# A change to a kernel

A Trainium2 kernel in raw Bass. Each change is traced through the code before it is run; then its result is given, and at the end why.

## The inputs

From the reference program:

~~~python
kernel_name = 'mk_gnn_resnorm_d4_gnn_r8_a627c1'
~~~

The reference program's inputs, by name, type and shape:

~~~text
x: float32 [6250, 48]
src: int32 [206250]
dst: int32 [206250]
edge_attr_40: float32 [206250, 40]
edge_type_8: int32 [206250]
edge_weight: float32 [206250]
edge_weight1: float32 [206250, 1]
node_type_119: int32 [6250]
node_vec: float32 [6250]
L0_gnn_weight1: float32 [8, 48, 48]
L0_gnn_weight2: float32 [8, 48, 48]
L0_gnn_bias1: float32 [48]
L0_gnn_bias2: float32 [48]
L3_gnn_W1: float32 [48, 40]
L3_gnn_b1: float32 [48]
L3_gnn_W2: float32 [48, 48]
L3_gnn_b2: float32 [48]
L3_gnn_emb: float32 [119, 32]
L3_gnn_adaptW: float32 [32, 32]
L3_gnn_gamma: float32 [48]
L3_gnn_beta: float32 [48]
~~~

## The kernel

This version passes the check below. Parts that the changes do not touch are left out, as marked.

~~~python
from contextlib import ExitStack
import numpy as np
import concourse.bass as bass
from concourse import mybir
F32 = mybir.dt.float32
BF16 = mybir.dt.bfloat16
I32 = mybir.dt.int32
I16 = mybir.dt.int16
U16 = mybir.dt.uint16
U8 = mybir.dt.uint8
F8 = mybir.dt.float8e4
ALU = mybir.AluOpType
ACT = mybir.ActivationFunctionType
AX_X = mybir.AxisListType.X
# ... lines 15 to 17 left out
P = 128
N_NODES, FEAT, N_EDGES = 6250, 48, 206250
RELS, ATTR, EMB = 8, 40, 32
N_BUCKETS = -(-N_NODES // P)
SLOTS = N_BUCKETS + 1
NODES = SLOTS * P
PAD_NODE = N_BUCKETS * P - 1
assert PAD_NODE >= N_NODES
TILES_IN = -(-N_EDGES // P)
GROUP = 8
GROUPS = -(-(TILES_IN + N_BUCKETS) // GROUP)
TILES = GROUPS * GROUP
QUAD = 4
QUADS_IN = TILES_IN // QUAD
QUADS = TILES // QUAD
assert QUADS_IN * QUAD == TILES_IN
BANK = 512
ACC_W = 50
PER_BANK = BANK // ACC_W
ACC_BANKS = SLOTS // PER_BANK
assert ACC_BANKS * PER_BANK == SLOTS
REC = 52
R_CW, R_LO, R_DST = FEAT, FEAT + 1, FEAT + 2
META = 4
HALF = P // 2
QH = QUAD * P // 2
M_LO, M_IDX, M_SRC, M_NORM = range(META)
# ... lines 45 to 56 left out
TCH = TILES // 4
R_LD, R_EX = R_CW, FEAT + 3
PARTS = 3
XW = PARTS * FEAT + PARTS
H2W = FEAT + EMB
EJ = EMB + 1
# ... lines 63 to 66 left out
TRIO = 3
# ... lines 68 to 74 left out
FROM = [max(0, (t - DRIFT) * N_NODES // N_EDGES) for t in range(TILES_IN)]
WIDE = [min(N_BUCKETS - 1, (t + DRIFT) * N_NODES // N_EDGES) - FROM[t] + 1 for t in range(TILES_IN)]
FROM += [N_BUCKETS - 1] * (-TILES_IN % GROUP)
WIDE += [1] * (-TILES_IN % GROUP)
assert min(WIDE) == 1 and max(WIDE) == SPAN
# ... lines 80 to 82 left out
assert len(RUNS) <= SLOTS
EW = FEAT + 1
# ... lines 85 to 88 left out
ICH = TILES_IN // 4
# ... lines 90 to 95 left out
def build(nc, A):
    with ExitStack() as ctx:
# ... lines 98 to 115 left out
        ident = sb("ident", [P, P])
        before = sb("before", [P, P])
# ... lines 118 to 159 left out
        assert 4 * TILES_IN >= SLOTS * P
# ... lines 161 to 179 left out
        V = VQ[:, 0:SLOTS * FEAT].rearrange("p (b w) -> p b w", w=FEAT)
# ... lines 181 to 190 left out
        W = WX[:, 0:2 * QUAD * SPAN * P].rearrange("p (s j n) -> p s j n", s=2, j=QUAD)
# ... lines 192 to 195 left out
        assert XT_SLOTS * P + H2_SLOTS * RELS * H2W <= RING * GROUP * X3_W
        dst_t = ex[:, :, :, :].rearrange("p s j n -> p (s j n)")[:, 0:BLOCKS_IN * P].bitcast(I32)
        ohT_e = ex[:, :, :, :].rearrange("p s j n -> p (s j n)").bitcast(BF16).rearrange("p (s h n) -> p s h n", s=2, h=SPAN)
        lo_16 = rb[:, :, :].rearrange("p s n -> p (s n)")[:, 0:BLOCKS_IN * P]
        h1 = W[0:2 * FEAT, :, :, :].rearrange("p s j n -> p (s j n)") \
            .rearrange("p (s q n) -> p s q n", s=2, q=PAIRS)
        W_g = W[:, :, :, :].rearrange("p s j (h n) -> p s (j h) n", n=P)
        hot = row_dst[:, 0:QUAD * SPAN * P].bitcast(BF16).rearrange("p (s j n) -> p s j n", s=2, j=QUAD)
        hot_lo = sb("hot_lo", [P, 2, QUAD, P], BF16)
        hi_hot = sb("hi_hot", [P, 2, QUAD, SLOTS], BF16)
        hi_hot_8 = hi_hot[:, :, :, :].rearrange("p s j n -> p (s j n)").bitcast(mybir.dt.float8e3)
        place_8 = hot_lo[:, :, :, :].rearrange("p s j n -> p (s j n)").rearrange("p (n j) -> p n j", j=GROUP)
        lo_b = mj_t[:, TILES_IN - TILES_IN // 2:TILES_IN].bitcast(BF16)
        assert TILES_IN % 2 == 0
        hot_w = WX[:, 0:2 * QUAD * SPAN * P].bitcast(BF16).rearrange("p (s h n j) -> p s h n j", s=2, h=SPAN, j=GROUP)
        parts_w = row_src[:, 0:4 * GROUP * FEAT].bitcast(F32).rearrange("p (s i j w) -> p s i j w", s=2, i=2, j=GROUP)
        parts_h = row_src[:, 0:4 * GROUP * FEAT].bitcast(BF16) \
            .rearrange("p (s i j w k) -> p s i j w k", s=2, i=2, j=GROUP, k=2)[:, :, :, :, :, 1]
        ring_h = ring[:, :, :, :].bitcast(BF16)[:, :, :, 1:2 * FEAT:2]
        free = meta_a[:, :, :].rearrange("p t w -> p (t w)")
        attr = free[:, 0:4 * QH].rearrange("p (s n) -> p s n", s=2)
        sT = free[:, 4 * QH:6 * QH].rearrange("p (s n) -> p s n", s=2)
        rec = free[:, 3072:3072 + RECS * QUAD * REC].rearrange("p (s j w) -> p s j w", s=RECS, j=QUAD)
        rec_i = rec.bitcast(I32)
        ex_t = row_dst[:, :].bitcast(F32)
        embs0 = VQ[:, 0:SLOTS * 2 * EMB].rearrange("p (b w) -> p b w", w=2 * EMB)
        ej_f = VQ[:, SLOTS * 2 * EMB:SLOTS * 2 * EMB + SLOTS * EJ].rearrange("p (b w) -> p b w", w=EJ)
        norm_c = VQ[:, 0:TILES_IN]
        max_c = norm_c
        dst_c = VQ[:, TILES_IN:2 * TILES_IN + 2].bitcast(I32)
        new_c = VQ[:, 2 * TILES_IN + 2:3 * TILES_IN + 3]
        max_t = VQ[:, TILES:TILES + BLOCKS_IN * P].rearrange("p (b n) -> p b n", n=P)
        c_hot = VQ[:, 2 * TILES:2 * TILES + 2 * GROUP * SLOTS].bitcast(BF16) \
            .rearrange("p (s k n j) -> p s k n j", s=2, k=2, j=GROUP)
        started = free[0:N_BUCKETS, 0:TILES]
        bt = free[:, TILES:2 * TILES]
        tens = free[:, 2 * TILES:3 * TILES]
        bt_i = free[:, 3 * TILES:4 * TILES].bitcast(I32)
        tile_hot = free[0:SLOTS, 0:TILES // 2].bitcast(BF16)[:, 0:TILES_IN + 1]
        ge_lt = free[0:SLOTS, TILES // 2:TILES // 2 + P].bitcast(BF16)
        cell_end = free[0:SLOTS, TILES // 2 + P:TILES // 2 + 3 * P].bitcast(BF16).rearrange("p (s n) -> p s n", s=2)
        cell_n = free[0:SLOTS, TILES // 2 + 3 * P:TILES // 2 + 3 * P + SLOTS]
        cell_s = free[0:SLOTS, TILES // 2 + 4 * P:TILES // 2 + 4 * P + 8]
# ... lines 239 to 244 stand in the diff
        big_h = big[:, :].bitcast(BF16)
        lo_s = big_h[:, 0:CTILES]
        lo_d = big_h[:, CTILES + 1:2 * CTILES + 1]
        ex_d = big[:, CTILES + 1:2 * CTILES + 1]
        XP = WX[:, 0:SLOTS * XW // 2].bitcast(BF16).rearrange("p (b w) -> p b w", w=XW)
        cell_in = ring_f[:, 0:2 * PER_SRC * META].rearrange("p (s t w) -> p s t w", s=2, w=META)
        cell_8 = ring_f[0:PER_SRC, 2 * PER_SRC * META:2 * PER_SRC * META + P].bitcast(U8) \
            .rearrange("p (s k n) -> p s k n", s=2, k=2)
        rb_8 = rb[:, :, :].rearrange("p s n -> p (s n)").bitcast(U8)[:, 0:6 * SG * P].rearrange("p (s n) -> p s n", s=6)
        cell_t = hot_lo[0:PER_SRC, :, :, :].rearrange("p s j n -> p (s j n)").bitcast(F32) \
            .rearrange("p (s n k) -> p s n k", s=2, k=2)
        TURNED = 1
        OWN_STEEP = 2.0 ** 16
        ALONE = SG - TURNED
        own_bias = ex_d[:, 0:TURNED * SGROUPS].rearrange("p (n j) -> p n j", j=TURNED)
        ohS_8 = hi_hot_8[:, 0:3 * TURNED * P].rearrange("p (s j n) -> p s j n", s=3, j=TURNED)
        cell_of = big[:, 2 * CTILES + 1:2 * CTILES + 1 + -(-CTILES // 2)].bitcast(BF16)[:, 0:CTILES]
        XP1 = XP.rearrange("p b (i w) -> p b i w", i=PARTS)
        XQ = until_sorted[:, 0:SLOTS * XW // 2].bitcast(BF16).rearrange("p (b w) -> p b w", w=XW)
        assert 2 * CTILES + 1 + -(-CTILES // 2) <= 4 * TILES_IN
        lo_k = at_table[:, 0:8 * PER_SRC].bitcast(F32).rearrange("p (s j) -> p s j", s=8)
        ohK_n = dst_i[:, 0:SG * P].bitcast(BF16).rearrange("p (s j n) -> p s j n", s=2, j=SG)
        blk_slots = [at_table[:, 8 * PER_SRC + i * SG * P // 4:8 * PER_SRC + (i + 1) * SG * P // 4].bitcast(U8) for i in range(3)] \
            + [rb[:, :, :].rearrange("p s n -> p (s n)").bitcast(U8)[:, i * SG * P:(i + 1) * SG * P] for i in range(3, 6)]
        STORES = len(blk_slots)
        assert 8 * PER_SRC + 3 * SG * P // 4 <= TILES and SG * P <= TILES_IN
        red = sb("red", [P, 2, QUAD, SPAN])
        carry = sb("carry", [P, 2])
        ps = ctx.enter_context(nc.psum_tensor("ps", [P, 8 * BANK], F32))
        def bank(i, n=BANK, parts=P, at=0):
            return ps[0:parts, i * BANK + at:i * BANK + at + n]
# ... lines 276 to 298 left out
        s_flagin, s_flagp, FLAG_FROM = s_b0in, s_b0, 2
# ... lines 300 to 310 left out
        s_lo, s_low = sem("s_lo"), sem("s_low")
# ... lines 312 to 354 left out
        s_bc = sem("s_bc")
        s_bcc = sem("s_bcc")
        s_ex = sem("s_ex")
        s_sq = sem("s_sq")
        s_sr = sem("s_sr")
        s_recl = [sem(f"s_recl{i}") for i in range(3)]
        s_dinv = sem("s_dinv")
        s_prod = sem("s_prod")
        s_oh = sem("s_oh")
        s_ohp = sem("s_ohp")
        s_ohT = sem("s_ohT")
        s_ei = sem("s_ei")
        s_eir = sem("s_eir")
        s_out = sem("s_out")
        s_oha, s_abs = sem("s_oha"), sem("s_abs")
        s_ohs, s_ng, s_blk, s_nr, s_nacc, s_xp, s_rest, s_lop, s_lop2 = (
            s_mval, s_mT, s_red, s_diag, s_bc, s_bcc, s_prod, s_ohp, s_ohT)
        s_pool, s_xq, s_vs, s_mean, s_dev, s_rstd = s_ei, s_eir, s_maxd, s_ytab, s_recl[0], s_recl[1]
        s_scaled, s_late = s_bt[1], s_end[1]
        s_own, s_owned = [s_hit[1], s_scan[1]], s_step[1]
        s_ohs2 = s_cmp[1]
        s_early, s_relc, s_emb3 = s_degh, s_mask, s_m2
        s_blke, BLKE = s_h1p, CHUNKS
        s_bcv, BCV = s_h1, SLOTS
        s_bca, BCA = s_h2p, SLOTS
        s_blkw = s_rowl = s_h2w + [s_tot[1], s_pre[1], s_nt[1]]
        BLKW = [16 * len(range(i, SLOTS, H2_SLOTS)) for i in range(H2_SLOTS)] + [0, 0, 0]
# ... lines 382 to 387 stand in the diff
        asks = []
        PLAN_AT = 78
        CELL_FROM = 8
        PIECES = 4 * N_BUCKETS
        COUNT_AT = [PLAN_AT + 1 + c * (GROUPS_IN - 10 - PLAN_AT) // PIECES for c in range(PIECES)]
        CELL_AT = [CELL_FROM + k * (PLAN_AT - CELL_FROM) // GROUPS_IN for k in range(GROUPS_IN)]
        EMB_AHEAD = 3
        def embs_in(n):
            c = n // CHUNK
            return (s_embg, s_emb2, s_emb3)[c % EMB_AHEAD], 16 * CHUNK * (c // EMB_AHEAD + 1)
        EMBS_0, EMBS_2 = (16 * CHUNK * len(range(i, CHUNKS, EMB_AHEAD)) for i in (0, 2))
        assert CHUNK * CHUNKS == SLOTS
        EARLY, REL_CONSTS = 3, 6
        PREP_FROM = 8
        B0_AT, FLAG_AT, FORM_AT = (6, 8), 11, 15
        LO_AT = 9
        def counted_at(g):
            return [c for c in range(PIECES) if COUNT_AT[c] == g]
        def cells_at(g):
            return [k for k in range(GROUPS_IN) if CELL_AT[k] == g]
        def tiles_of(k):
            return range(k * GROUP, min((k + 1) * GROUP, TILES_IN))
        assert max(COUNT_AT) < GROUPS_IN - 6 and max(CELL_AT) < PLAN_AT
        MAX_AT = 12
        COS_AT = max(COUNT_AT) + 1 + 21 // 3
        assert COS_AT < GROUPS_IN
        FIRST_NORM_AT = 4
        NORM_AT = FIRST_NORM_AT + 7
# ... lines 416 to 443 left out
        assert STORES == 6
# ... lines 445 to 468 left out
        assert 5 * SUPER * P <= 4 * TILES_IN and LOADS_AHEAD == 6
# ... lines 470 to 489 left out
        assert PLACES > QUADS_IN + ROWS_LAG
        BEHIND = [n for n in range(SGROUPS) if STEP_AT[n + 1] >= QUADS_IN]
        EARLY_LOADS_AT, EARLY_STORES = QUADS_IN + ROWS_LAG + 2, 120
        assert (17 * PER_SRC + PER_SRC - 1) // SG < EARLY_STORES and (2 * LOADS_AHEAD * PER_SRC) // SG < EARLY_STORES
# ... lines 494 to 499 left out
        assert COUNTED == list(range(REDUCED, SGROUPS)) and SUMMED * PER_SRC <= REDUCED * SG and SUMMED_AT < STEP_AT[REDUCED]
# ... lines 501 to 507 left out
        GIVE_BANKS = (6, 2)
# ... lines 509 to 531 left out
        assert blk_at + 6 * blk_w // 4 + 2 * blk_w <= TILES * META
        place_ps = bank(7, P)
        gate_at = 6 * QH
        gate_n = free[:, gate_at:gate_at + 4 * SG * REC].rearrange("p (s j w) -> p s j w", s=4, j=SG)
        assert gate_at + 4 * SG * REC <= 4736
# ... lines 537 to 541 left out
        assert msg_at + part_w <= RING * GROUP * X3_W and part_w <= SLOTS * FEAT and rows_at + 2 * part_w <= TILES * META
# ... lines 543 to 550 left out
        elu = free[:, gate_at:gate_at + SUPER * FEAT].rearrange("p (b w) -> p b w", w=FEAT)
        assert LATE[1] - LATE[0] <= SUPER and gate_at + SUPER * FEAT <= 3072
# ... lines 553 to 564 left out
        def _(sp):
# ... lines 566 to 568 left out
            def row_load(g):
# ... lines 570 to 573 left out
                sp.dma_start(rb[:, g % 3, 0:GROUP * P],
                             lo_rows[g * GROUP:(g + 1) * GROUP, :].rearrange("(a t) n -> a (t n)", a=1)
                             .to_broadcast([P, GROUP * P])).then_inc(s_rowe[g % 3], 16)
# ... lines 577 to 582 left out
            early(ident[:, :], A["const"][0])
# ... lines 584 to 609 left out
            sp.dma_start(fix_from, A["fix_from"].to_broadcast([P, TILES_IN])).then_inc(s_edges, 16)
# ... lines 611 to 620 left out
            def late_consts():
# ... lines 622 to 627 left out
                const(rb2[:, :], A["bias2"].rearrange("(a b) -> a b", a=1).to_broadcast([P, FEAT]))
                const(gamma[:, :], A["gamma"].rearrange("(a b) -> a b", a=1).to_broadcast([P, FEAT]))
                const(beta[:, :], A["beta"].rearrange("(a b) -> a b", a=1).to_broadcast([P, FEAT]))
# ... lines 631 to 633 left out
            assert n_const[0] == N_FIRST
            for c in range(CHUNKS):
# ... lines 636 to 640 left out
                if c == LO_AT:
                    sp.wait_ge(s_lo, 1)
# ... lines 643 to 648 left out
            assert n_const[0] == N_CONSTS
# ... lines 650 to 655 left out
            for g in range(3, GROUPS_IN):
                row_load(g)
                if g - 3 < INITS:
                    gs = slice((g - 3) * RGROUPS // INITS, (g - 2) * RGROUPS // INITS)
                    sp.dma_start(dv[:, gs, :], default[:, None, :].to_broadcast([P, gs.stop - gs.start, GROUP * REC])) \
# ... lines 661 to 704 left out
            def rows_load(n):
# ... lines 706 to 714 left out
                sp.dma_start(rb_8[:, n % 3, :], src_rows[n * SG:(n + 1) * SG, :].rearrange("(a t) n -> a (t n)", a=1)
                             .to_broadcast([P, SG * P])).then_inc(s_rowd[n % 3], 16)
# ... lines 717 to 772 left out
            assert early_loads == LOADS_AHEAD
# ... lines 774 to 781 left out
            def last_rows_load(n):
# ... lines 783 to 785 left out
                sp.dma_start(rb_8[:, n % STORES, :], dst_rows[n * SG:(n + 1) * SG, :].rearrange("(a t) n -> a (t n)", a=1)
                             .to_broadcast([P, SG * P])).then_inc(s_rowl[n % STORES], 16)
# ... lines 788 to 806 left out
            for i, c in enumerate(ENDS_ORDER):
# ... lines 808 to 815 left out
        def _(pool):
# ... lines 817 to 829 left out
            with pool.If(pool.value_load(flag[0:1, 0:1], min_val=0, max_val=1)):
                for h in halves:
                    pool.dma_start(by_dst_v[:, h, :], default_meta[:, None, :].to_broadcast([P, GROUPS // 2, GROUP * META])) \
# ... lines 833 to 925 left out
            with pool.If(pool.value_load(far[0:1, 1:2], min_val=0, max_val=1)):
# ... lines 927 to 946 left out
                for a, b in list(zip(STARTS, CHUNK_ENDS))[1:]:
                    if a == LATE[0]:
                        pool.wait_ge(s_late, 1)
                    link(pool.tensor_tensor(V[:, a:b, :], X[:, a:b, :], dinv[:, a:b][:, :, None].to_broadcast([P, b - a, FEAT]),
                                            ALU.mult))
                    split_chunk(V[:, a:b, :], Q[:, a:b, :], XP, a, b, s_scaled)
                for k in (1, 2):
                    for c, (a, b) in enumerate(zip(STARTS, CHUNK_ENDS)):
                        v, q, x = V[:, a:b, :], Q[:, a:b, :], X[:, a:b, :]
                        by = lambda s: s[:, a:b][:, :, None].to_broadcast([P, b - a, FEAT])
# ... lines 957 to 985 left out
        def _(pe):
            pe.wait_ge(s_early, 16 * EARLY)
            pe.matmul(bank(7, EMB), embT[:, :], adaptT[:, :], start=True, stop=True).then_inc(s_embp, 1)
            pe.transpose(bank(7, EMB, at=64), embT[:, :], ident[0:EMB, 0:EMB]).then_inc(s_embp, 1)
            def relation_in(c):
# ... lines 991 to 993 left out
                for q in range(PAIRS):
                    for i in range(CHUNK):
                        rows = slice(i * HALF, i * HALF + FEAT)
                        mm = pe.matmul(bank(H1_BANKS[c % 2][i], P, 2 * FEAT, q * P), rw1[rows, q, :],
                                       xT[rows, c % XT_SLOTS, :], start=True, stop=True)
                mm.then_inc(s_h1p, 1)
            def relation_out(c):
                for i in range(CHUNK):
# ... lines 1002 to 1007 left out
                    for q in range(PAIRS):
                        mm = pe.matmul(bank(7 if n % 2 else 4, 2 * FEAT, P, q * 2 * FEAT),
                                       h1[:, c % 2, q, i * P:(i + 1) * P], rw2[:, q, :], start=True, stop=True)
                    mm.then_inc(s_h2p, 1)
            def first_buckets(u):
                pe.wait_ge(s_b0in, u + 1)
                for i in range(2):
                    mm = pe.matmul(bank(i, ICH), first[:, :], count[:, (2 * u + i) * ICH:(2 * u + i + 1) * ICH],
                                   start=True, stop=True)
                mm.then_inc(s_b0, 1)
            pe.wait_ge(s_relc, 16 * REL_CONSTS)
            relation_in(0)
            for c in range(CHUNKS):
# ... lines 1021 to 1027 left out
                if c == FLAG_AT:
                    pe.wait_ge(s_flagin, FLAG_FROM + 1)
                    pe.matmul(bank(0, 1), ones[:, :], faults[:, 0:1], start=True, stop=True).then_inc(s_flagp, 1)
                if c == FORM_AT:
                    pe.wait_ge(s_flagin, FLAG_FROM + 2)
                    pe.matmul(bank(1, 2), ones[:, :], faults[:, 0:6:5], start=True, stop=True).then_inc(s_flagp, 1)
# ... lines 1034 to 1079 left out
            def sum_quads(k, g, width, between=None):
# ... lines 1081 to 1087 left out
                    pe.wait_ge(s_rown, gg + 1)
                for i in range(2):
                    pe.wait_ge(s_w, 2 * gg + i + 1)
                    for j in range(QUAD):
                        t = i * QUAD + j
                        for h, regs in enumerate((here, after)):
                            mm = pe.matmul(ps[:, bass.ds(regs[t], width)], W[:, i, j, h * P:(h + 1) * P],
                                           ring[:, gg % RING, t, 0:width], start=False, stop=False,
                                           skip_group_check=True)
                    mm.then_inc(s_used, 1)
                    if between and i == 0:
                        between(1)
            def sum_group(k, g, width, rhs, weights, slots):
                gg = k * GROUPS + g
                regs = offsets(PE_ONLY, AT_SRC, g * GROUP, GROUP)
                pe.wait_ge(s_gat[gg % RING], 16 * GROUP * (gg // RING + 1))
                pe.wait_ge(s_w, 2 * gg + 2)
                for j in range(GROUP):
                    mm = pe.matmul(ps[:, bass.ds(regs[j], width)], weights[:, gg % slots, j, :], rhs(gg, j),
                                   start=False, stop=False, skip_group_check=True)
                mm.then_inc(s_used, 2)
            def degree(q):
                pe.wait_ge(s_degh, 16 * EARLY + q + 1)
                for j in range(QUAD):
                    mm = pe.matmul(bank(2, SLOTS), hot_lo[:, q % 2, j, :], hi_hot[:, q % 2, j, :],
                                   start=(q == 0 and j == 0), stop=(q == QUADS_IN - 1 and j == QUAD - 1))
                mm.then_inc(s_deg, 1)
# ... lines 1115 to 1124 stand in the diff
                else:
                    pe.wait_ge(s_maxl, 32)
                for b in range(4 * i, min(4 * i + 4, BLOCKS_IN)):
                    n = min(P, TILES_IN - b * P)
                    mm = pe.transpose(bank(6, n, at=(b % 4) * P), max_t[0:n, b, :], ident[0:n, 0:n])
                mm.then_inc(s_maxT, 1)
            def edge_terms(g):
                def terms(i):
                    if i > 0:
                        return
                    pe.wait_ge(s_ohe, g + 1)
                    if g >= 1:
                        pe.wait_ge(s_ejr, g)
                    for j, T in enumerate(tiles_of(g)):
                        last = (WIDE[T] - 1, PARTS - 1)
                        for h in range(WIDE[T]):
                            for k in range(PARTS):
                                at = (FROM[T] + h) * EJ_W + k * EJ
                                mm = pe.matmul(bank(7, EJ, at=j * EJ), ohT_e[:, g % 2, h, j * P:(j + 1) * P],
                                               ej_p[:, at:at + EJ], start=(h == k == 0), stop=((h, k) == last))
                    mm.then_inc(s_ej, 1)
                return terms
            def sum_fixed(g, between):
                between(0)
                pe.wait_ge(s_w, 2 * g + 2)
                for j, T in enumerate(tiles_of(g)):
                    for h in range(WIDE[T]):
                        for rows in (ring_h[:, g % RING, j, :], parts_h[:, g % 2, 0, j, :], parts_h[:, g % 2, 1, j, :]):
                            mm = pe.matmul(acc_of(FROM[T] + h, FEAT), hot_w[:, g % 2, h, :, j], rows,
                                           start=False, stop=False, skip_group_check=True)
                mm.then_inc(s_used, 2)
            def first_layer(fixed):
                zero_acc()
                for g in range(GROUPS_IN):
                    if fixed:
                        sum_fixed(g, edge_terms(g))
                    else:
                        sum_quads(0, g, FEAT, edge_terms(g))
                    if MAX_AT <= g < MAX_AT + 4:
                        max_blocks(g - MAX_AT)
                    for k in cells_at(g):
                        cell_count(k)
# ... lines 1167 to 1172 stand in the diff
            pe.wait_ge(s_epi, 1)
            with pe.If(pe.value_load(form[0:1, 0:1], min_val=0, max_val=1)):
                first_layer(False)
            with pe.If(pe.value_load(form[0:1, 1:2], min_val=0, max_val=1)):
                first_layer(True)
            pe.wait_ge(s_fault, 1)
            pe.matmul(bank(6, 6), ones[:, :], faults[:, :], start=True, stop=True).then_inc(s_faultp, 1)
            def hidden(q, loaded):
                c = q // 2
                if q % 2 == 0:
                    pe.wait_ge(loaded[c % 2], 32 * (c // 2 + 1))
                if q >= 1:
                    pe.wait_ge(s_s, q)
                at = (q % 2) * QH
                pe.matmul(bank(4, QH, FEAT), w1T[0:ATTR, :], attr[0:ATTR, c % 2, at:at + QH], start=True, stop=True)
                pe.matmul(ps[HALF:HALF + FEAT, 4 * BANK:4 * BANK + QH], w1T[HALF:HALF + ATTR, :],
                          attr[HALF:HALF + ATTR, c % 2, at:at + QH], start=True, stop=True).then_inc(s_sp, 1)
            def gate(r):
                pe.wait_ge(s_s, r + 1)
                if r >= 1:
                    pe.wait_ge(s_rec, r)
                for j in range(2):
                    mm = pe.matmul(bank(6, 2 * FEAT, at=j * 2 * FEAT), sT[0:HALF + FEAT + 1, r % 2, j * P:(j + 1) * P],
                                   w2T[:, :], start=True, stop=True)
                mm.then_inc(s_gp, 1)
            pe.wait_ge(s_far, 1)
            with pe.If(pe.value_load(far[0:1, 0:1], min_val=0, max_val=1)):
                for g in range(GROUPS_IN, GROUPS):
                    sum_quads(0, g, FEAT)
                pe.wait_ge(s_epi, 2)
                for h in range(2 * QUADS):
# ... lines 1204 to 1207 left out
                    for j in range(2):
                        for n in range(SPAN):
                            mm = pe.transpose(bank(h % 2, P, at=(2 * j + n) * P),
                                              ex[:, q % 2, 2 * u + j, n * P:(n + 1) * P], ident[:, :])
                    mm.then_inc(s_mT, 1)
# ... lines 1213 to 1239 left out
                for g in range(-1, GROUPS + 1):
                    n = g + 1
                    if n < GROUPS:
# ... lines 1243 to 1245 left out
                        for j in range(GROUP):
                            mm = pe.transpose(bank(5 + j // 4, P, at=(j % 4) * P), W3[:, n % 4, j, :], ident[:, :])
                            if j % 4 == 3:
                                mm.then_inc(s_ohp, 1)
                    if 0 <= g < GROUPS:
# ... lines 1251 to 1254 left out
                        for j in range(GROUP):
                            mm = pe.matmul(bank(7, EMB, at=j * EMB), oh_T[:, g % 2, j, :],
                                           emb_of[:, bass.ds(eregs[j], EMB)], start=True, stop=True)
                        mm.then_inc(s_ei, 1)
                    if g >= 1:
                        sum_group(4, g - 1, FEAT + 1, lambda gg, j: msg[:, gg % 2, j, 0:FEAT + 1], W3, 4)
            with pe.If(pe.value_load(far[0:1, 1:2], min_val=0, max_val=1)):
# ... lines 1262 to 1265 left out
                def sum_parts(m, w):
                    for j in range(SG):
                        if m >= SGROUPS:
                            chunk_ready(2, m % SGROUPS * SG + j)
                        for i in range(PARTS):
                            mm = pe.matmul(bank(take_bank(m), w, at=j * w),
# ... lines 1272 to 1274 left out
                    mm.then_inc(s_ng, 1)
# ... lines 1276 to 1282 left out
                def attend_give(n):
# ... lines 1284 to 1288 left out
                    for j in range(SG):
                        T = n * SG + j
# ... lines 1291 to 1295 left out
                        mm = pe.matmul(bank(2 + d % 2, XW), ohS_n[:, n % 3, :, j], uppers(n, j, EW),
                                       start=(T % PER_SRC == 0), stop=(T % PER_SRC == PER_SRC - 1))
                    mm.then_inc(s_nr, 1)
                def count_cells(r):
# ... lines 1300 to 1308 left out
                    for i in range(min(TRIO, CELLS - r * TRIO)):
# ... lines 1310 to 1312 left out
                        mm = pe.matmul(bank(count_bank(r), P, at=i * P), ohS_n[:, a % 3, :, u * TRIO + i], ohK_n[:, a % 2, u * TRIO + i, :],
                                       start=True, stop=True)
                    mm.then_inc(s_blk, 1)
# ... lines 1316 to 1331 left out
                def propagate(g):
# ... lines 1333 to 1340 left out
                    for b in range(g * N_BUCKETS, (g + 1) * N_BUCKETS):
# ... lines 1342 to 1354 left out
                        for j in range(ns):
                            mm = pe.matmul(sums(j), blk_h[:, b % 4, j * P:(j + 1) * P], (XP if k == 0 else XQ)[:, d, 0:w],
                                           start=False, stop=False, skip_group_check=True)
                        mm.then_inc(s_bp, 1)
# ... lines 1359 to 1364 left out
                def give(m):
# ... lines 1366 to 1369 left out
                    for j in range(SG):
                        T = n * SG + j
# ... lines 1372 to 1377 left out
                        mm = pe.matmul(bank(GIVE_BANKS[s % 2], PARTS * FEAT), hots, uppers(m, j, FEAT),
                                       start=(T % PER_SRC == 0), stop=(T % PER_SRC == PER_SRC - 1))
                    mm.then_inc(s_nr, 1)
# ... lines 1381 to 1391 left out
        def _(act):
# ... lines 1393 to 1422 left out
            def gates(q, near):
# ... lines 1424 to 1433 left out
                ts = slice(q * QUAD, (q + 1) * QUAD)
                act.activation(rec[:, q % RECS, :, R_CW:R_LO + 1].rearrange("p j w -> p w j"),
                               until_sorted[:, 0:2 * TILES_IN].rearrange("p (w t) -> p w t", w=2)[:, :, ts], ACT.Copy)
                if near:
                    act.activation(rec[:, q % RECS, :, R_EX], ex_t[:, ts], ACT.Copy).then_inc(s_small, 1)
                else:
                    act.activation(rec_i[:, q % RECS, :, R_DST], dst_i[:, ts], ACT.Copy).then_inc(s_small, 1)
# ... lines 1441 to 1446 left out
            with act.If(act.value_load(far[0:1, 0:1], min_val=0, max_val=1)):
# ... lines 1448 to 1462 left out
                for b in range(SLOTS):
                    if b >= 2:
                        act.wait_ge(s_bc, b - 1)
                    act.activation(W[:, b % 2, 0, 0:P], ident[:, :], ACT.Copy, scale=seg_max[:, b:b + 1]).then_inc(s_diag, 1)
# ... lines 1467 to 1596 left out
        def _(dve):
# ... lines 1598 to 1634 left out
            def edges_ready():
# ... lines 1636 to 1652 left out
                dve.tensor_tensor(lo_16.rearrange("p (b n) -> p b n", n=P), dst_3,
                                  start_t[:, :, None].to_broadcast([P, BLOCKS_IN, P]), ALU.subtract).then_inc(s_lo, 1)
# ... lines 1655 to 1657 left out
                for i in range(4):
                    dve.wait_ge(s_b0, i // 2 + 1)
                    ts = slice(i * ICH, (i + 1) * ICH)
                    dve.tensor_copy(bt[:, ts], bank(i % 2, ICH))
                    last = dve.scalar_tensor_tensor(meta_b[:, ts, M_LO], bank(i % 2, ICH), -float(P), dst_i[:, ts],
                                                    ALU.mult, ALU.add)
                    if i % 2 == 1:
                        link(last)
# ... lines 1666 to 1682 left out
                for i, (t, u) in enumerate(RUNS):
                    last = dve.tensor_reduce(small[:, 7, i:i + 1], lo_fix[:, t:u], AX_X, ALU.max)
                    if i % 12 == 11:
                        yield
                link(last)
# ... lines 1688 to 1697 left out
                dve.wait_ge(s_flagp, FLAG_FROM + 1)
                dve.tensor_scalar(flag[:, :], bank(0, 1), 0.5, None, ALU.is_gt).then_inc(s_flag, 1)
                yield
                dve.wait_ge(s_flagp, FLAG_FROM + 2)
# ... lines 1702 to 1706 left out
            for n in range(SLOTS):
# ... lines 1708 to 1713 left out
                dve.tensor_copy(h2[:, n % H2_SLOTS, :, FEAT:H2W], embs0[:, n, 0:EMB][:, None, :].to_broadcast([P, RELS, EMB]))
# ... lines 1715 to 1728 left out
            def totals(o, link):
                for b in range(N_BUCKETS):
                    link(dve.tensor_scalar(hit[:, b % 2, :], bucket[:, :], float(b), 0.0, ALU.is_equal, ALU.add,
# ... lines 1732 to 1734 left out
            def tables(o, link, tile_no=tile_no):
# ... lines 1736 to 1752 left out
                for i in range(4):
                    ts = slice(i * TCH, (i + 1) * TCH)
                    dve.tensor_scalar(started[:, ts], tile_no[0:N_BUCKETS, ts], small[0:N_BUCKETS, 5, 0:1], None,
                                      ALU.is_ge).then_inc(s_cmp[o], 1)
                    dve.wait_ge(s_bt[o], i + 1)
                    link(dve.tensor_scalar(bt[:, ts], bank(6, TCH), float(N_BUCKETS - 1), None, ALU.min))
# ... lines 1759 to 1762 left out
            def mark_bucket(o, b):
                dve.tensor_scalar(hit[:, b % 2, :], bucket[:, :], float(b), None, ALU.is_equal).then_inc(s_hit[o], 1)
# ... lines 1765 to 1840 left out
            def bc(ap):
                return ap[:, :, None].to_broadcast([P, SLOTS, FEAT])
# ... lines 1843 to 1866 left out
            def weights(k):
                first = k * GROUPS
                for g in range(GROUPS):
# ... lines 1870 to 1872 left out
                    for j in range(GROUP):
                        last = dve.tensor_scalar(W_g[:, gg % 2, j, :], iota[:, 0:P],
                                                 meta_a[:, g * GROUP + j, R_LO - FEAT:R_LO - FEAT + 1], None,
                                                 ALU.is_equal)
                    last.then_inc(s_w, 2)
# ... lines 1878 to 1889 left out
            def scan_mask():
# ... lines 1891 to 1895 left out
                link(dve.tensor_tensor(faults[:, 2:3], dst_c[:, 1:2], dst_c[:, TILES_IN:TILES_IN + 1], ALU.is_equal))
                link(dve.tensor_tensor(new_c, a, b, ALU.not_equal))
                link(dve.tensor_scalar(new_c, new_c, NEG, None, ALU.mult))
                link(dve.memset(shifted[:, :], 0.0))
            def scan_both(begin, end, last):
                link(dve.tensor_tensor_scan(count, new_c[:, 0:TILES_IN], norm_c, begin, ALU.add, ALU.max))
                ins = dve.tensor_tensor_scan(scratch[:, ::-1], new_c[:, 1:TILES_IN + 1][:, ::-1], norm_c[:, ::-1], end,
                                             ALU.add, ALU.max)
                if last:
                    link(ins)
                    dve.tensor_tensor(max_c, count, scratch, ALU.max).then_inc(s_max, 1)
                else:
                    ins.then_inc(s_shift, 1)
            def max_quads(i):
                dve.wait_ge(s_maxT, i + 1)
                ts = slice(i * 4 * P, min((i + 1) * 4 * P, TILES_IN))
                dve.tensor_tensor(ex_t[:, ts], meta_b[:, ts, M_NORM], bank(6, ts.stop - ts.start), ALU.subtract) \
                    .then_inc(s_maxs, 1)
                if i == 3:
                    dve.wait_ge(s_maxs, 4)
                    dve.tensor_copy(red[:, 0, 0:1, 0], zeros_c[:, 0:1]).then_inc(s_exq, 1)
            dst_b = hit[:, 1, :]
            def split_dst():
                link(dve.tensor_scalar(scratch_i, dst_i[:, :], P.bit_length() - 1, None, ALU.logical_shift_right))
                link(dve.tensor_copy(dst_b, scratch_i))
            def cell_hots(k):
                ts = tiles_of(k)
                n, t = len(ts), ts[0]
                if k >= 2:
                    dve.wait_ge(s_cnt, k - 1)
                for i, of in enumerate((bucket, dst_b)):
                    last = dve.tensor_tensor(c_hot[:, k % 2, i, :, 0:n],
                                             of[:, t:t + n][:, None, :].to_broadcast([P, SLOTS, n]),
                                             place_8[:, 0:SLOTS, 0:n], ALU.is_equal)
# ... lines 1930 to 1935 stand in the diff
                link(dve.tensor_scalar(cell_i[:, 1:2], cell_i[:, 0:1], 7, None, ALU.logical_shift_right))
                link(dve.tensor_scalar(cell_i[:, 2:3], cell_i[:, 0:1], P - 1, None, ALU.bitwise_and))
                dve.tensor_copy(cell_s[:, 0:2], cell_i[:, 1:3]).then_inc(s_ctot, 1)
                dve.wait_ge(s_cend, 1)
                link(dve.tensor_copy(cell_s[:, 4:6], bank(6, 2, SLOTS)))
                link(dve.scalar_tensor_tensor(cell_i[:, 0:1], cell_s[:, 4:5], float(P), cell_s[:, 5:6], ALU.mult, ALU.add))
                link(dve.tensor_tensor(faults[0:SLOTS, 4:5], cell_i[:, 0:1], bound_c[:, :], ALU.is_gt))
                link(dve.tensor_scalar(cell_i[:, 1:2], cell_i[:, 0:1], 7, None, ALU.logical_shift_right))
                link(dve.tensor_scalar(cell_i[:, 2:3], cell_i[:, 0:1], P - 1, None, ALU.bitwise_and))
                link(dve.tensor_copy(cell_s[:, 6:8], cell_i[:, 1:3]))
                link(dve.memset(tile_hot[:, 0:1], 0.0))
                link(dve.tensor_scalar(tile_hot[:, 1:TILES_IN + 1], tile_no[:, 0:TILES_IN], cell_s[:, 6:7], None, ALU.is_equal))
                link(dve.tensor_scalar(ge_lt[:, 0:P], iota[0:SLOTS, 0:P], cell_s[:, 7:8], None, ALU.is_ge))
                link(dve.tensor_scalar(ge_lt[:, P:2 * P], iota[0:SLOTS, 0:P], cell_s[:, 7:8], None, ALU.is_lt))
            def mark_cells(b):
                dve.tensor_scalar(cell_end[:, b % 2, :], ge_lt, cell_n[:, b:b + 1], None, ALU.mult)
                dve.tensor_scalar(hit[:, b % 2, :], bucket[:, :], float(b), None, ALU.is_equal).then_inc(s_hit2, 1)
            def cell_piece(c):
                b, i = divmod(c, 4)
                dve.wait_ge(s_step2, c + 1)
                t0 = i * ICH
                ranks = bank(5 + i % 2, ICH)
                dve.tensor_tensor_scan(ranks, ranks, zeros_b[:, 0:ICH], carry[:, (c - 1) % 2:(c - 1) % 2 + 1] if i else 0.0,
                                       ALU.add, ALU.add).then_inc(s_scan2, 1)
                dve.wait_ge(s_scan2, c + 1)
                if i < 3:
                    link(dve.tensor_copy(carry[:, c % 2:c % 2 + 1], ranks[:, ICH - 1:ICH]))
# ... lines 1963 to 2004 left out
            def edge_hots(g):
# ... lines 2006 to 2008 left out
                last = dve.tensor_scalar(ohT_e[:, g % 2, 0, :], rb[:, g % 3, 0:GROUP * P], place_c[:, 0:1], None,
                                         ALU.is_equal)
                both = [t for t in tiles_of(g) if WIDE[t] > 1]
                if both:
                    ps_ = slice((both[0] - g * GROUP) * P, (both[-1] + 1 - g * GROUP) * P)
                    last = dve.tensor_scalar(ohT_e[:, g % 2, 1, ps_], rb[:, g % 3, ps_], place_c[:, 1:2], None,
                                             ALU.is_equal)
                last.then_inc(s_ohe, 1)
            def adapt_group(g):
                ts = tiles_of(g)
                n = len(ts)
# ... lines 2020 to 2024 left out
                dve.tensor_copy(mj_t[:, ts[0]:ts[0] + n], terms[:, :, EMB])
# ... lines 2026 to 2028 left out
                dve.tensor_reduce(adapt_t[:, ts[0]:ts[0] + n], prod_t[:, 0:n, :], AX_X, ALU.add).then_inc(s_adapt, 1)
            def edge_weights(q):
                if q >= 2:
                    dve.wait_ge(s_used, q - 1)
                for j in range(QUAD):
                    t = q * QUAD + j
                    if q < 2 * GROUPS_IN:
                        last = dve.tensor_scalar(W[:, q % 2, j, :], iota[:, :], meta_b[:, t, M_LO:M_LO + 1], None,
                                                 ALU.is_equal)
                    else:
                        last = dve.tensor_scalar(W[:, q % 2, j, :], iota[:, :], meta_b[:, t, M_LO:M_LO + 1],
                                                 meta_b[:, t, M_NORM:M_NORM + 1], ALU.is_equal, ALU.mult)
                last.then_inc(s_w, 1)
# ... lines 2042 to 2046 left out
            def place_hots(g):
                ts = tiles_of(g)
                n, t = len(ts), ts[0]
                if g >= 2:
                    dve.wait_ge(s_used, 2 * (g - 1))
                dve.tensor_tensor(hot_w[:, g % 2, 0, :, 0:n], lo_b[:, t:t + n][:, None, :].to_broadcast([P, P, n]),
                                  place_8[:, :, 0:n], ALU.is_equal)
                both = [T for T in ts if WIDE[T] > 1]
                if both:
                    a, b = both[0], both[-1] + 1
                    link(dve.tensor_scalar(lo_2[:, g % 2, 0:b - a], lo_b[:, a:b], -float(P), None, ALU.add))
                    dve.tensor_tensor(hot_w[:, g % 2, 1, :, a - t:b - t],
                                      lo_2[:, g % 2, 0:b - a][:, None, :].to_broadcast([P, P, b - a]),
                                      place_8[:, :, a - t:b - t], ALU.is_equal)
# ... lines 2061 to 2110 left out
            dve.tensor_copy(place_8, iota_b[:, 0:P][:, :, None].to_broadcast([P, P, GROUP])).then_inc(s_place, 1)
# ... lines 2112 to 2118 left out
            assert chain[0] == counts
# ... lines 2120 to 2129 left out
            def relations():
                for k in range(ACC_BANKS):
                    last = dve.tensor_tensor(banks(V)[:, k], acc[:, k, :, 0:FEAT],
                                             rb2[:, None, :].to_broadcast([P, PER_BANK, FEAT]), ALU.add)
                last.then_inc(s_epi, 1)
                dve.wait_ge(s_epi, 2)
            def cell_tables_of(d):
# ... lines 2137 to 2139 left out
                for k, f in enumerate((R_LO, R_LD)):
# ... lines 2141 to 2149 left out
            def bias_rows():
                for h in (32, HALF + 32):
                    last = dve.memset(sT[h:h + 32, :, :], 1.0)
                return last
# ... lines 2154 to 2158 left out
            def of_quad(x, r):
                return x[:, r * QUAD:(r + 1) * QUAD].rearrange("p (k j) -> p k j", k=2)[:, :, :, None] \
                    .to_broadcast([P, 2, 2, FEAT])
            def far_gates():
# ... lines 2163 to 2165 left out
                for q in range(QUADS_IN + 1):
                    if q < QUADS_IN:
                        if q >= 2:
                            dve.wait_ge(s_deg, q - 1)
                        for j in range(QUAD):
                            t = q * QUAD + j
                            dve.tensor_scalar(hot_lo[:, q % 2, j, :], iota_b[:, 0:P], lo_src[:, t:t + 1], None, ALU.is_equal)
                        dve.tensor_tensor(hi_hot[:, q % 2, :, :],
                                          bucket[:, q * QUAD:(q + 1) * QUAD][:, :, None].to_broadcast([P, QUAD, SLOTS]),
                                          iota_b[:, None, 0:SLOTS].to_broadcast([P, QUAD, SLOTS]),
                                          ALU.is_equal).then_inc(s_degh, 1)
# ... lines 2177 to 2187 left out
            def attend(sums):
# ... lines 2189 to 2192 left out
                if sums is not None:
                    for k in range(ACC_BANKS):
                        inv = small[:, 5, k * PER_BANK:(k + 1) * PER_BANK]
                        last = dve.tensor_tensor(banks(V)[:, k], sums[:, k, :, 0:FEAT],
                                                 inv[:, :, None].to_broadcast([P, PER_BANK, FEAT]), ALU.mult)
                else:
                    last = dve.tensor_tensor(V[:, :, :], V[:, :, :], bc(small[:, 5, :]), ALU.mult)
                last.then_inc(s_epi, 1)
# ... lines 2201 to 2207 left out
            def finish():
# ... lines 2209 to 2211 left out
                link(dve.tensor_tensor(V[:, :, :], V[:, :, :], gamma[:, None, :].to_broadcast(row), ALU.mult))
                link(dve.tensor_tensor(V[:, :, :], V[:, :, :], beta[:, None, :].to_broadcast(row), ALU.add))
# ... lines 2214 to 2216 left out
            def far_rest():
# ... lines 2218 to 2226 left out
                def mask(q):
                    if q >= 2:
                        dve.wait_ge(s_mval, q - 1)
                    for j in range(QUAD):
                        last = dve.tensor_scalar(hot[:, q % 2, j, :], iota_b[:, :],
                                                 meta_b[:, q * QUAD + j, M_LO:M_LO + 1], NEG, ALU.not_equal, ALU.mult)
                    last.then_inc(s_mask, 1)
# ... lines 2234 to 2266 left out
                for q in range(QUADS):
                    qq = QUADS + q
                    dve.wait_ge(s_used, qq - 1)
                    for j in range(QUAD):
                        last = dve.tensor_scalar(hot[:, q % 2, j, :], iota_b[:, :],
                                                 meta_b[:, q * QUAD + j, M_LO:M_LO + 1], None, ALU.is_equal)
                    link(last)
# ... lines 2274 to 2280 left out
                for k in (2, 3):
# ... lines 2282 to 2285 left out
                    for i in range(ACC_BANKS):
                        last = dve.tensor_tensor(banks(V)[:, i], acc[:, i, :, 0:FEAT], banks(V)[:, i], ALU.add)
                    last.then_inc(s_epi, 1)
# ... lines 2289 to 2295 left out
                for k in range(ACC_BANKS):
                    last = dve.tensor_copy(emb_of_v[:, k, :, 0:EMB], embs[:, k * PER_BANK:(k + 1) * PER_BANK, 0:EMB])
                link(last)
                dve.tensor_copy(embs[:, :, EMB - 1], node_mj[:, :]).then_inc(s_ytab, 1)
                def one_hots(g):
# ... lines 2301 to 2303 left out
                    for j in range(GROUP):
                        last = dve.tensor_scalar(W3[:, g % 4, j, :], iota[:, 0:P], rec_in[:, g % 3, j, R_LO:R_LO + 1], None,
                                                 ALU.is_equal)
                    last.then_inc(s_oh, 1)
                one_hots(0)
                one_hots(1)
                for g in range(GROUPS):
# ... lines 2311 to 2328 left out
                    dve.tensor_tensor(m, rin[:, :, 0:FEAT], adapt[:, :, None].to_broadcast(full), ALU.add) \
# ... lines 2330 to 2332 left out
                    dve.tensor_tensor(m, m, wgt[:, :, None].to_broadcast(full), ALU.mult).then_inc(s_w, 2)
# ... lines 2334 to 2337 left out
                for k in range(ACC_BANKS):
                    inv = small[:, 5, k * PER_BANK:(k + 1) * PER_BANK]
                    last = dve.tensor_tensor(banks(V)[:, k], acc[:, k, :, 0:FEAT],
                                             inv[:, :, None].to_broadcast([P, PER_BANK, FEAT]), ALU.mult)
                link(last)
# ... lines 2343 to 2352 left out
            def near_rest():
# ... lines 2354 to 2398 left out
                def build_S(m):
# ... lines 2400 to 2403 left out
                    dve.tensor_tensor(ohS_n[:, m % 3, :, 0:tiles],
                                      lo[:, n * SG:n * SG + tiles][:, None, :].to_broadcast([P, P, tiles]),
                                      place_ps[:, :, None].to_broadcast([P, P, tiles]), ALU.is_equal).then_inc(s_ohs, 1)
                def build_K(a):
                    if a >= 2:
                        dve.wait_ge(s_blk, 3 * (a - 1))
                    for d, j0, j1, at in pieces(a):
                        full = [P, j1 - j0, P]
                        dve.tensor_tensor(ohK_n[:, a % 2, at:at + j1 - j0, :],
                                          lo_k[:, d % 8, j0:j1][:, :, None].to_broadcast(full),
                                          place_ps[:, None, :].to_broadcast(full), ALU.is_equal)
# ... lines 2415 to 2423 left out
                def attend_rows(n):
# ... lines 2425 to 2431 left out
                    by = ex_d[:, n * SG:(n + 1) * SG][:, :, None].to_broadcast([P, SG, EW])
# ... lines 2433 to 2457 left out
                def attend_chunk(a, b, apart=5):
                    v, x, e = V[:, a:b, :], X[:, a:b, :], elu[:, 0:b - a, :]
                    tot, mean = small[:, 5, a:b], small[:, 3, a:b]
                    by = lambda s: s[:, :, None].to_broadcast([P, b - a, FEAT])
# ... lines 2462 to 2522 left out
                def scaled_chunk(c):
# ... lines 2524 to 2526 left out
                    link(dve.tensor_tensor(v, X[:, a:b, :], dinv[:, a:b][:, :, None].to_broadcast([P, b - a, FEAT]), ALU.mult))
# ... lines 2528 to 2597 left out
                assert STARTS[-1] == LATE[0]
                for b in range(N_BLOCKS):
# ... lines 2600 to 2602 left out
                    if b == STARTS[-1] - 1:
                        assert not queue
# ... lines 2605 to 2630 left out
                def of_end(c):
                    a, b = ENDS[c]
                    wide = lambda s: s[:, :, None].to_broadcast([P, b - a, FEAT])
# ... lines 2634 to 2654 left out
                def shifted_rows(c):
                    v, x, _, _, _, _ = of_end(c)
                    row = [P, ENDS[c][1] - ENDS[c][0], FEAT]
                    link(dve.tensor_tensor(v, v, gamma[:, None, :].to_broadcast(row), ALU.mult))
                    link(dve.tensor_tensor(v, v, beta[:, None, :].to_broadcast(row), ALU.add))
# ... lines 2660 to 2760 left out
~~~

## The check

Each version is built for the chip and then run in the instruction-level simulator with its race detector on. The run must end, and the outputs must be finite and agree with the reference within bounds. A version can fail by a data race, a semaphore race, a deadlock, NaN or inf, wrong values, a read of memory that it has not written, or a refusal by the build. The simulator fills memory that was never written with NaN and refuses most reads of bytes that still belong to an earlier tile. The race detector takes semaphore waits and drains, with what follows from them, as order. Queue order serves between TensorE's matmuls and transposes, except in the row-tile case below; on another engine it does not order a compute instruction's write after an earlier compute instruction's read, whatever the distance. It also counts as data races, when nothing orders them, two engines on one PSUM bank and 32-partition quadrant, reads included; two matmuls from different row tiles of one tiling mode into one bank and quadrant; and two Pool instructions in which different Q7 cores both read or both write the same 16 partitions, the cores being counted from each operand's start partition. A wait on an engine's compute instruction covers its earlier compute instructions. Most reads of SBUF or PSUM bytes last written under another tensor's name are refused, padding included.

## Change 1, to the kernel above

~~~diff
--- before.py
+++ after.py
@@ -239,6 +239,8 @@
         cell_i = free[0:SLOTS, TILES // 2 + 4 * P + 8:TILES // 2 + 4 * P + 12].bitcast(I32)
         ej_p = free[:, TILES:TILES + SLOTS * EJ_W // 2].bitcast(BF16)
         lo_2 = free[:, 4140:4140 + GROUP].bitcast(BF16).rearrange("p (s j) -> p s j", s=2)
+        pair_n = free[0:2 * SLOTS, 4420:4420 + 2 * SLOTS]
+        assert TILES_IN % 2 == 0 and 2 * SLOTS <= P and 4420 + 2 * SLOTS <= 4736
         adapt_t = free[:, 4736:4736 + TILES_IN]
         prod_t = free[:, 6352:6352 + GROUP * EMB].rearrange("p (j w) -> p j w", j=GROUP)
         assert TILES + SLOTS * EJ_W // 2 <= 4140 and 3072 + RECS * QUAD * REC <= 4736
@@ -382,6 +384,7 @@
         s_bl = s_rowe + s_xT[0:3]
         BL = [16 * len(range(i, GROUPS_IN, 3)) for i in range(3)] + [16 * len(range(i, CHUNKS, XT_SLOTS)) for i in range(3)]
         s_bp = s_recl[2]
+        s_cpair, s_cadd, CPAIR, CADD = s_lo, s_flagp, 2, FLAG_FROM + 3
         block = ctx.enter_context(nc.Block())
         n_const = [0]
         N_FIRST, N_CONSTS = 16 * 9, 16 * 23
@@ -1115,10 +1118,16 @@
             def cell_count(k):
                 pe.wait_ge(s_chot, k + 1)
                 ts = tiles_of(k)
-                for j, t in enumerate(ts):
-                    mm = pe.matmul(bank(5, SLOTS, SLOTS), c_hot[:, k % 2, 1, :, j], c_hot[:, k % 2, 0, :, j],
-                                   start=(t == 0), stop=(t == TILES_IN - 1))
+                for j in range(0, len(ts), 2):
+                    mm = pe.matmul(bank(5, 2 * SLOTS, 2 * SLOTS), c_hot[:, k % 2, 1, :, j:j + 2], c_hot[:, k % 2, 0, :, j:j + 2],
+                                   start=(ts[j] == 0), stop=(ts[j] + 2 == TILES_IN))
                 mm.then_inc(s_cnt, 1)
+            def add_counts():
+                pe.wait_ge(s_cpair, CPAIR)
+                for i in range(2):
+                    mm = pe.matmul(bank(5, SLOTS, SLOTS), ident[0:2 * SLOTS, i:2 * SLOTS:2], pair_n[:, i:2 * SLOTS:2],
+                                   start=(i == 0), stop=(i == 1))
+                mm.then_inc(s_cadd, 1)
             def max_blocks(i):
                 if i >= 1:
                     pe.wait_ge(s_maxs, i)
@@ -1167,6 +1176,7 @@
                     for c in counted_at(g):
                         cell_steps(c)
                     if g == PLAN_AT:
+                        add_counts()
                         pe.wait_ge(s_ctot, 1)
                         pe.matmul(bank(6, 2, SLOTS), upto[0:SLOTS, 0:SLOTS], cell_s[:, 0:2], start=True, stop=True) \
                             .then_inc(s_cend, 1)
@@ -1930,6 +1940,8 @@
                 last.then_inc(s_chot, 1)
             def cell_tables():
                 dve.wait_ge(s_cnt, GROUPS_IN)
+                dve.tensor_copy(pair_n, bank(5, 2 * SLOTS, 2 * SLOTS)).then_inc(s_cpair, 1)
+                dve.wait_ge(s_cadd, CADD)
                 link(dve.tensor_scalar(cell_n, bank(5, SLOTS, SLOTS), -1.0, None, ALU.mult))
                 link(dve.tensor_reduce(cell_s[:, 2:3], bank(5, SLOTS, SLOTS), AX_X, ALU.add))
                 link(dve.tensor_copy(cell_i[:, 0:1], cell_s[:, 2:3]))
~~~

### Trace

**Step 1. The hunks.**
- Hunk 1 adds `pair_n = free[0:2 * SLOTS, 4420:4420 + 2 * SLOTS]`, a float32 view of `meta_a`, with asserts.
- Hunk 2 names `s_cpair = s_lo` with count 2, and `s_cadd = s_flagp` with count `FLAG_FROM + 3`.
- Hunk 3 makes `cell_count` take two tiles per matmul into `bank(5, 2 * SLOTS, 2 * SLOTS)`, and adds `add_counts`, which writes `bank(5, SLOTS, SLOTS)` from `ident` and `pair_n`.
- Hunk 4 calls `add_counts()` at `g == PLAN_AT`, ahead of the wait on `s_ctot`.
- Hunk 5 has `cell_tables` copy bank 5 to `pair_n`, increment `s_cpair`, and wait on `s_cadd`.

**Step 2. The sizes.** 6250 nodes give `N_BUCKETS` = 49 and `SLOTS` = 50. 206250 edges give `TILES_IN` = 1612, which is even. 1612 is 201 * 8 + 4, so there are 202 input groups and the last holds 4 tiles. `GROUPS` is 208 and `TILES` is 1664. `pair_n` has 100 rows and columns 4420 to 4520. All three asserts hold: 1612 is even, 100 <= 128, 4520 <= 4736.

**Step 3. Does the paired matmul count the right thing?** `c_hot` is `p (s k n j)` with `j=GROUP`. The operand `c_hot[:, k % 2, 1, :, j:j + 2]` is [128, 50, 2], with steps 8 and 1, so its flat column is 2a + u for bucket a and tile u. Output row 2a + u, column 2b + v holds the sum over edges p of dst(a, u) * src(b, v). Only u = v is a real count; the others pair different edges.
- First trip, k = 0: j = 0, 2, 4, 6, with `start` only at `ts[0] == 0`.
- Middle trip, k = 100: tiles 800 to 807, four matmuls, no start or stop.
- Last trip, k = 201: tiles 1608 to 1611, j = 0 and 2. `1610 + 2 == 1612` sets stop.

No odd tail exists, so column `j + 1` always lies among the `0:n` that `cell_hots` writes.

**Step 4. Does the sum pick the u = v entries?** For i, the stationary operand is `ident[0:100, i:100:2]`, 50 columns, and the moving one `pair_n[:, i:100:2]`, 50 columns. The output at (m, n) is the sum over r of ident[r, i + 2m] * pair_n[r, i + 2n], which is pair_n[i + 2m, i + 2n]. That is u = v = i. Adding i = 0 (start) and i = 1 gives the count of dst bucket m, src bucket n, in the old orientation. The values are whole numbers in float32 multiplied by one, so nothing is lost in a float32 product.

**Step 5. Are the operands legal?** The stationary operand has 128 partitions and 100 columns, the output 100 partitions and 100 float32 columns: 400 bytes, inside one bank. The two free dims of the operand step within a partition row. The Trainium skill's SBUF page describes operands as start address plus step/count pairs up to 4-D, with later steps staying along the partition, and 8 and 1 do so. Both `add_counts` operands are float32 starting at partition 0, K = 100. A builder rule against a three-dimensional operand beside a two-dimensional output is not visible; flat sizes agree.

**Step 6. Does the wider output disturb bank 5?** 100 rows touch all four quadrants, where 50 touched two. On the printed lines `acc` has 50 // 10 = 5 banks, `max_blocks` uses bank 6, `edge_terms` bank 7, and `cell_piece` takes banks 5 and 6 only from `COUNT_AT` >= 79. `H1_BANKS` and its readers' waits are left out; they belong to the relation loop before the first layer. The group opened at t = 0 is the only one in bank 5 until `add_counts`, so its `first_mm` clears nobody's bits. The second start, i = 0, clears the bank's bits after the pairs have been copied out, and i = 1 adds onto it.

**Step 7. Order around bank 5.** The Vector engine runs `dve.wait_ge(s_cnt, GROUPS_IN)`, 202 increments, so every pair matmul has finished when `tensor_copy(pair_n, bank(5, ...))` reads. TensorE runs `pe.wait_ge(s_cpair, CPAIR)` before overwriting the bank and before reading `pair_n`. The Vector engine then runs `dve.wait_ge(s_cadd, CADD)` before the `cell_n` and `tensor_reduce` reads. Those reads come before the `s_ctot` increment that TensorE waits for, so the later `cell_steps` writes follow them. No two engines hold the bank together.

**Step 8. Semaphore values.** `s_lo` gets 1 in `edges_ready`, which the sync queue awaits with `sp.wait_ge(s_lo, 1)`. The copy makes it 2, from the same Vector engine, so 2 cannot be reached without the copy on the printed lines. `s_flagp` is `s_b0`: `first_buckets` gives 1 and 2, `FLAG_AT` gives 3, `FORM_AT` gives 4, and `add_counts` gives 5, which equals `FLAG_FROM + 3`. Both first-layer branches call it once, and the printed design selects one form. The waits for 3 and 4 are met by earlier TensorE increments in queue order. Further increments of either semaphore, if any, lie in left-out lines.

**Step 9. Can the handshake lock?** At g = 78 TensorE has issued all `cell_count` calls, since `max(CELL_AT) < PLAN_AT`. It then waits for the copy, which needs only `s_cnt` 202. The Vector engine waits for the two matmuls, which need only the copy. TensorE already stopped there for `s_ctot`, so the Vector engine must reach `cell_tables` by then in either case. The chain is acyclic.

**Step 10. Who else uses columns 4420 to 4520?**
- `ej_p` and `lo_2` end at or below 4148, `adapt_t` starts at 4736 and `prod_t` at 6352, so the live neighbours are clear.
- `rec` spans from 3072 up to at most 4736 and may cover the place, but it also covers part of `ej_p`, which `edge_terms` reads to the last group; it belongs after this layer.
- `tens`, 3328 to 4992, overlaps too. Its accesses are in left-out lines of the sorting tables; any earlier Vector access is followed by `s_chot`, which TensorE awaits before giving `s_cnt`.
- `gate_n` and later block areas belong to later phases.

The copy writes all 100 by 100 words that the matmuls read, under `meta_a`, so none is unwritten.

**Step 11. Vector chain.** The copy carries its own increment and is not passed to `link`, so `assert chain[0] == counts` is undisturbed.

**Step 12. Weighing.** The arithmetic, accumulation flags, bank handover and semaphore counts agree on every printed line. The riskiest new access is the overwrite of bank 5 by `add_counts` with its read of `pair_n`, closed by `pe.wait_ge(s_cpair, CPAIR)` and `dve.wait_ge(s_cadd, CADD)`. What remains is the builder's view of the three-dimensional operand and unseen uses of the reused semaphores and columns. The forecast is that the version will pass.

Verdict before the run: it passes the check (chance of passing: 84 in 100).

### Result

The version was refused by the build.

~~~text
AssertionError: matmul: the stationary operand (lhsT) lowers to [[9728, 128], [8, 50], [1, 2]], which must be a [K, M] pattern with exactly one free dimension (got 3 dims including the partition dim); slice or rearrange lhsT so its free dims merge (the compiler back end: "RHS AP can only have one free dimension")
  line 988, in build: @block.tensor
  line 1185, in _: first_layer(False)
  line 1175, in first_layer: cell_count(k)
  line 1122, in cell_count: mm = pe.matmul(bank(5, 2 * SLOTS, 2 * SLOTS), c_hot[:, k % 2, 1, :, j:j + 2], c_hot[:, k % 2, 0, :, j:j + 2],
~~~

## Trying a fix

The build refuses the stationary operand of the paired matmul in `cell_count`: [[9728, 128], [8, 50], [1, 2]] has two free dims where one is allowed. `c_hot` is stored as `p (s k n j)` with `j=GROUP`, so bucket steps by 8 elements and tile by 1. The slice `c_hot[:, k % 2, 1, :, j:j + 2]`, brought in by the change, takes 2 of every 8 elements, and steps 8 and 1 cannot merge; the old slice with a single `j` had only [8, 50]. Step 5 checked the general operand form and missed this rule. A repair can make each tile pair's 100 columns one run. Storing `c_hot` as `p (s k j n)` does so in the same bytes; its writer in `cell_hots` and the selection in `add_counts` must follow that order.

~~~diff
--- before.py
+++ after.py
@@ -227,5 +227,5 @@
         max_t = VQ[:, TILES:TILES + BLOCKS_IN * P].rearrange("p (b n) -> p b n", n=P)
         c_hot = VQ[:, 2 * TILES:2 * TILES + 2 * GROUP * SLOTS].bitcast(BF16) \
-            .rearrange("p (s k n j) -> p s k n j", s=2, k=2, j=GROUP)
+            .rearrange("p (s k j n) -> p s k j n", s=2, k=2, j=GROUP)
         started = free[0:N_BUCKETS, 0:TILES]
         bt = free[:, TILES:2 * TILES]
@@ -1120,5 +1120,7 @@
                 ts = tiles_of(k)
                 for j in range(0, len(ts), 2):
-                    mm = pe.matmul(bank(5, 2 * SLOTS, 2 * SLOTS), c_hot[:, k % 2, 1, :, j:j + 2], c_hot[:, k % 2, 0, :, j:j + 2],
+                    mm = pe.matmul(bank(5, 2 * SLOTS, 2 * SLOTS),
+                                   c_hot[:, k % 2, 1, j:j + 2, :].rearrange("p u n -> p (u n)"),
+                                   c_hot[:, k % 2, 0, j:j + 2, :].rearrange("p u n -> p (u n)"),
                                    start=(ts[j] == 0), stop=(ts[j] + 2 == TILES_IN))
                 mm.then_inc(s_cnt, 1)
@@ -1126,5 +1128,6 @@
                 pe.wait_ge(s_cpair, CPAIR)
                 for i in range(2):
-                    mm = pe.matmul(bank(5, SLOTS, SLOTS), ident[0:2 * SLOTS, i:2 * SLOTS:2], pair_n[:, i:2 * SLOTS:2],
+                    mm = pe.matmul(bank(5, SLOTS, SLOTS), ident[0:2 * SLOTS, i * SLOTS:(i + 1) * SLOTS],
+                                   pair_n[:, i * SLOTS:(i + 1) * SLOTS],
                                    start=(i == 0), stop=(i == 1))
                 mm.then_inc(s_cadd, 1)
@@ -1935,7 +1938,7 @@
                     dve.wait_ge(s_cnt, k - 1)
                 for i, of in enumerate((bucket, dst_b)):
-                    last = dve.tensor_tensor(c_hot[:, k % 2, i, :, 0:n],
-                                             of[:, t:t + n][:, None, :].to_broadcast([P, SLOTS, n]),
-                                             place_8[:, 0:SLOTS, 0:n], ALU.is_equal)
+                    last = dve.tensor_tensor(c_hot[:, k % 2, i, 0:n, :],
+                                             of[:, t:t + n][:, :, None].to_broadcast([P, n, SLOTS]),
+                                             iota_b[:, None, 0:SLOTS].to_broadcast([P, n, SLOTS]), ALU.is_equal)
                 last.then_inc(s_chot, 1)
             def cell_tables():
~~~

Each pair becomes one run of 100 elements, and the two diagonal 50 by 50 blocks of `pair_n` hold the real counts, which `add_counts` sums in the old orientation. `cell_hots` takes the form `far_gates` uses for `hi_hot`, and `iota_b` is what fills `place_8`. The space total and increments stay. The risks are an unseen user of the old layout, and left-out uses of bank 5, columns 4420 to 4520 or the reused semaphores, which the refusal hid. Chance of passing: 82 in 100.

The patched version passed the check.

The run confirms that one run of 100 columns per pair satisfies the builder, and that the reordered counts, semaphores and memory use pass the check; the patched version was not run on a chip. It cures the fault for the check, adds no wait, and keeps the pairing and the handover. No run tested the new `add_counts` blocks or the moving operand's reshaping alone.

## Why change 1 failed

The deciding rule comes from the builder's message: a matmul's stationary operand must lower to [K, M] with exactly one free dimension. Two free dims of more than one element each merge only where the outer step equals the inner count times the inner step. The SBUF page of the Trainium skill gives the general 4-D operand form; for a stationary operand the builder's rule is narrower. Before the change, `c_hot[:, k % 2, 1, :, j]` fixed `j` by an integer, so a stepped but single free dim remained.

On a chip. The build refuses this version, so no program exists and nothing reaches a chip.

The trace in hindsight. Step 5 went wrong. Step 3 had "steps 8 and 1", but step 5 closed it with "later steps staying along the partition, and 8 and 1 do so", taking the general 4-D operand form as the limit for a stationary operand. Its remaining doubt, "a three-dimensional operand beside a two-dimensional output", was answered by "flat sizes agree", which says nothing of whether lhsT's own free dims merge. Step 12 kept the doubt and still forecast a pass.

The printed code gave a hint. Other stationary slices written out there have one free dim: `hot_w[:, g % 2, h, :, j]`, `ohS_n[:, n % 3, :, j]`, `W[:, i, j, h * P:(h + 1) * P]`. The new one takes a two-wide slice in an inner dim beside a full outer dim.

The pairing argument of step 3 and the handover of steps 7 to 9 hold in the patched version. Its columns run tile first, then bucket, so the real counts of step 4 now lie in two diagonal 50 by 50 blocks, which `add_counts` sums in the same orientation.

To carry over. When a matmul's stationary operand is widened from one index to a slice, write out its step/count pairs and check that they merge into a single free dimension, since the builder asks exactly one of lhsT.
